# Relation-coefficient matmuls moved to bf16 parts, with the start-up loads, the transpose banks and the PE and DVE order around them rearranged

A Trainium2 kernel in raw Bass, reviewed for correctness before it was run.

## The reference

~~~python
import numpy as np
import jax
import jax.numpy as jnp
def _softmax(x, axis=-1):
    return jax.nn.softmax(x, axis=axis)
def _gelu(x):
    return jax.nn.gelu(x, approximate=True)
def _silu(x):
    return jax.nn.silu(x)
def _sigmoid(x):
    return jax.nn.sigmoid(x)
def _layernorm(x, axis=-1, eps=1e-05):
    m = jnp.mean(x, axis=axis, keepdims=True)
    v = jnp.var(x, axis=axis, keepdims=True)
    return (x - m) / jnp.sqrt(v + eps)
def _scatter_add(tgt, idx, src, axis=0):
    return tgt.at[idx].add(src)
def _segment_sum(src, seg, n):
    return jax.ops.segment_sum(src, seg, n)
kernel_name = 'mk_gnn_resnorm_d2_gnn_r32_7c126a'
def setup_inputs(seed: int=0):
    np.random.seed(seed)
    _w = jnp.asarray
    def _rec_inputs():
        import jax
        import jax.numpy as jnp
        _gk = jax.random.key(seed)
        x = -0.000202 + 1 * jax.random.normal(jax.random.fold_in(_gk, 1), (3125, 128), jnp.float32)
        _s = jax.random.randint(jax.random.fold_in(_gk, 2), (25000,), 0, 3125, jnp.int32)
        _d = jax.random.randint(jax.random.fold_in(_gk, 3), (25000,), 0, 3125, jnp.int32)
        _loop = jnp.arange(3125, dtype=jnp.int32)
        src = jnp.concatenate([_s, _d, _loop])
        dst = jnp.concatenate([_d, _s, _loop])
        _o = jnp.argsort(dst, stable=True)
        src = src[_o]
        dst = dst[_o]
        edge_type_32 = jax.random.randint(jax.random.fold_in(_gk, 13), (53125,), 0, 32, jnp.int32)
        edge_weight1 = jax.random.uniform(jax.random.fold_in(_gk, 14), (53125, 1), jnp.float32, 0.0, 0.999998)
        return (x, src, dst, edge_type_32, edge_weight1)
    x, src, dst, edge_type_32, edge_weight1 = _rec_inputs()
    def _L0_gnn_setup():
        import jax, jax.numpy as jnp
        import numpy as np
        N_NODES = 50000
        N_EDGES = 25000
        IN_DIM = 128
        HID_DIM = 128
        BN_EPS = 1e-05
        key = jax.random.key(seed)
        ks = jax.random.split(key, 7)
        x = jax.random.normal(ks[0], (N_NODES, IN_DIM), dtype=jnp.float32)
        edge_index = jax.random.randint(ks[1], (2, N_EDGES), 0, N_NODES, dtype=jnp.int32)
        edge_attr = jax.random.uniform(ks[2], (N_EDGES, 1), dtype=jnp.float32)
        W = jax.random.normal(ks[3], (IN_DIM, HID_DIM), dtype=jnp.float32) / np.sqrt(IN_DIM)
        b = jnp.zeros((HID_DIM,), dtype=jnp.float32)
        gamma = jnp.ones((HID_DIM,), dtype=jnp.float32)
        beta = jnp.zeros((HID_DIM,), dtype=jnp.float32)
        return {'x': x, 'edge_index': edge_index, 'edge_attr': edge_attr, 'W': W, 'b': b, 'gamma': gamma, 'beta': beta}
    _L0_gnn_all = _L0_gnn_setup()
    _L0_gnn_in = {k: v for k, v in _L0_gnn_all.items() if k in ('W', 'b', 'gamma', 'beta')}
    del _L0_gnn_all
    def _L1_gnn_setup():
        import jax, jax.numpy as jnp
        import numpy as np
        N_NODES = 50000
        N_EDGES = 15625
        IN_FEAT = 128
        OUT_FEAT = 128
        NUM_RELS = 32
        NUM_BASES = 8
        key = jax.random.key(seed)
        ks = jax.random.split(key, 8)
        h = jax.random.normal(ks[0], (N_NODES, IN_FEAT), dtype=jnp.float32)
        src = jax.random.randint(ks[1], (N_EDGES,), 0, N_NODES, dtype=jnp.int32)
        dst = jax.random.randint(ks[2], (N_EDGES,), 0, N_NODES, dtype=jnp.int32)
        etype = jax.random.randint(ks[3], (N_EDGES,), 0, NUM_RELS, dtype=jnp.int32)
        norm = jax.random.uniform(ks[4], (N_EDGES, 1), dtype=jnp.float32)
        weight = jax.random.normal(ks[5], (NUM_BASES, IN_FEAT, OUT_FEAT), dtype=jnp.float32) * 0.05
        w_comp = jax.random.normal(ks[6], (NUM_RELS, NUM_BASES), dtype=jnp.float32) * 0.3
        bias_param = jax.random.normal(ks[7], (OUT_FEAT,), dtype=jnp.float32) * 0.05
        return {'h': h, 'src': src, 'dst': dst, 'etype': etype, 'norm': norm, 'weight': weight, 'w_comp': w_comp, 'bias_param': bias_param}
    _L1_gnn_all = _L1_gnn_setup()
    _L1_gnn_in = {k: v for k, v in _L1_gnn_all.items() if k in ('weight', 'w_comp', 'bias_param')}
    del _L1_gnn_all
    return {'x': x, 'src': src, 'dst': dst, 'edge_type_32': edge_type_32, 'edge_weight1': edge_weight1, 'L0_gnn_W': _L0_gnn_in['W'], 'L0_gnn_b': _L0_gnn_in['b'], 'L0_gnn_gamma': _L0_gnn_in['gamma'], 'L0_gnn_beta': _L0_gnn_in['beta'], 'L1_gnn_weight': _L1_gnn_in['weight'], 'L1_gnn_w_comp': _L1_gnn_in['w_comp'], 'L1_gnn_bias_param': _L1_gnn_in['bias_param']}
def reference(x, src, dst, edge_type_32, edge_weight1, L0_gnn_W, L0_gnn_b, L0_gnn_gamma, L0_gnn_beta, L1_gnn_weight, L1_gnn_w_comp, L1_gnn_bias_param):
    import jax
    import jax.numpy as jnp
    def _L0_gnn_ref(x, edge_index, edge_attr, W, b, gamma, beta):
        import jax, jax.numpy as jnp
        import numpy as np
        N_NODES = 50000
        N_EDGES = 25000
        IN_DIM = 128
        HID_DIM = 128
        BN_EPS = 1e-05
        n = x.shape[0]
        loop = jnp.arange(n, dtype=edge_index.dtype)
        src = jnp.concatenate([edge_index[0], loop])
        dst = jnp.concatenate([edge_index[1], loop])
        deg = jax.ops.segment_sum(jnp.ones_like(dst, dtype=x.dtype), dst, num_segments=n)
        dinv = jnp.where(deg > 0, jax.lax.rsqrt(deg), 0.0)
        norm = dinv[src] * dinv[dst]
        h = x @ W
        msg = h[src] * norm[:, None]
        agg = jax.ops.segment_sum(msg, dst, num_segments=n) + b
        y = jax.nn.relu(agg)
        mean = jnp.mean(y, axis=0)
        var = jnp.var(y, axis=0)
        return gamma * (y - mean) * jax.lax.rsqrt(var + BN_EPS) + beta
    def _L1_gnn_ref(h, src, dst, etype, norm, weight, w_comp, bias_param):
        import jax, jax.numpy as jnp
        import numpy as np
        N_NODES = 50000
        N_EDGES = 15625
        IN_FEAT = 128
        OUT_FEAT = 128
        NUM_RELS = 32
        NUM_BASES = 8
        hsrc = h[src]
        coef = w_comp[etype]
        msg = jnp.zeros((hsrc.shape[0], weight.shape[2]), dtype=h.dtype)
        for b in range(weight.shape[0]):
            msg = msg + hsrc @ weight[b] * coef[:, b][:, None]
        msg = msg * norm
        node_repr = jax.ops.segment_sum(msg, dst, num_segments=h.shape[0])
        node_repr = node_repr + bias_param
        return jax.nn.relu(node_repr)
    edge_index = jnp.stack([src, dst])
    x = _layernorm(x + _L0_gnn_ref(x, edge_index, edge_weight1, L0_gnn_W, L0_gnn_b, L0_gnn_gamma, L0_gnn_beta), axis=-1)
    x = _layernorm(x + _L1_gnn_ref(x, src, dst, edge_type_32, edge_weight1, L1_gnn_weight, L1_gnn_w_comp, L1_gnn_bias_param), axis=-1)
    return x
_drawn_inputs = setup_inputs
def setup_inputs(seed=0):
    import zlib
    import numpy as np
    out = dict(_drawn_inputs(seed))
    spreads = {'L0_gnn_b': (0.0, 0.1), 'L0_gnn_gamma': (1.0, 0.2), 'L0_gnn_beta': (0.0, 0.1)}
    factors = {}
    for name, (base, spread) in spreads.items():
        noise = np.random.default_rng([zlib.crc32(name.encode()), seed]).standard_normal(out[name].shape)
        drawn = base * np.exp(spread * noise) if base else spread * noise
        out[name] = jnp.asarray(drawn.astype(out[name].dtype))
    for name, factor in factors.items():
        out[name] = (out[name] * factor).astype(out[name].dtype)
    return out
~~~

## The kernel before

This version passed the check below.

Parts that the change does not touch are left out, as marked.

~~~python
from contextlib import ExitStack
import concourse.bass as bass
import numpy as np
from concourse import mybir
F32 = mybir.dt.float32
BF16 = mybir.dt.bfloat16
FP16 = mybir.dt.float16
I32 = mybir.dt.int32
ALU = mybir.AluOpType
ACT = mybir.ActivationFunctionType
AX_X = mybir.AxisListType.X
P = 128
EPS = 1e-5
def gnn_kernel(nc, x, src, dst, etype, eweight, w0, b0, gamma, beta, w1, wcomp, b1, out, xs_dram, x1_dram):
    N, D = x.shape
    E = src.shape[0]
    K = w1.shape[0]
    R = wcomp.shape[0]
    assert D == P
    TILES = -(-E // P)
    UNIT = 32
    TILES = -(-TILES // UNIT) * UNIT
    HB = -(-N // P)
    NTAIL = N - (HB - 1) * P
    NPAD = HB * P
    WIN = 12
    LAST_BASE = NPAD - WIN
    PASSES = -(-N // WIN) + 1
    KEYS = HB * WIN
    BATCH = 18
    GB = 8
    NB = TILES // (BATCH + GB)
    DENSE = NB * BATCH
    BW = BATCH * WIN
    TG = -(-TILES // P)
    TLAST = TILES - (TG - 1) * P
    FULL_ROWS = E // P - (TG - 1) * P
    REST = E % P
    HALF = 8
    RING = 2 * HALF
    QUAD = 4
    NQ = RING // QUAD
    RINGS = TILES // RING
    STEPS = RINGS + 1
    GROUPS = P // R
    GT = TILES // GROUPS
    CT = 8
    CHUNKS = GT // CT
    CW = CT * GROUPS * K
    TYPE_SLOTS = 3
    EARLY = 9
    X1_PARTS = 3
    QH = -(-HB // 4)
# ... lines 54 to 56 left out
    with ExitStack() as ctx:
        def sb(name, shape, dt):
            return ctx.enter_context(nc.sbuf_tensor(name, shape, dt))
        def ps(name, shape, dt=F32):
            return ctx.enter_context(nc.psum_tensor(name, shape, dt))
        def sem(name):
            return ctx.enter_context(nc.semaphore(name))
# ... lines 64 to 71 left out
        rel_id = sb("rel_id", [P, 1], F32)
        X = sb("X", [P, HB, D], F32)
        W0 = sb("W0", [P, D], F32)
        W1 = sb("W1", [P, K, D], F32)
        beta_all = sb("beta_all", [P, D], F32)
        b0_col = sb("b0_col", [P, 1], F32)
        gamma_col = sb("gamma_col", [P, 1], F32)
        b1_col = sb("b1_col", [P, 1], F32)
        wblk = sb("wblk", [P, GROUPS, K], F32)
        ew_t = sb("ew_t", [P, TG, P], F32)
        base_t = sb("base_t", [P, TG], F32)
        max_t = sb("max_t", [P, TG], F32)
        rel = sb("rel", [P, TILES], F32)
        relw = sb("relw", [P, TILES], F32)
        ew = sb("ew", [P, TILES], F32)
        src_i = sb("src_i", [P, TILES + RING], I32)
        ohw = sb("ohw", [P, TILES, WIN], BF16)
        zeros = sb("zeros", [P, P], BF16)
        base_row0 = sb("base_row0", [1, TG * P], F32)
# ... lines 91 to 100 left out
        OHS = 2 * BATCH
# ... lines 102 to 104 left out
        sum1 = late[:, 0:NPAD]
        def inside(space, at, dt, *dims):
            words = -(-int(np.prod(dims)) * (4 if dt in (F32, I32) else 2) // 4)
            assert at + words <= space.shape[1]
# ... lines 109 to 119 left out
        keys_room = sb("keys_room", [P, OHS * KEYS // 2], F32)
        oh_key, at = inside(keys_room, 0, BF16, OHS, KEYS)
        G, at = inside(keys_room, 0, F32, RING, D)
        ITEMS = TG * WIN
        hist_lo = oh_key[:, :, :].rearrange("p s k -> p (s k)")[:, 0:ITEMS * P].rearrange("p (q n) -> p q n", n=P)
        Y_all = sb("Y", [P, HB * D], F32)
        Y = Y_all[:, :].rearrange("p (h f) -> p h f", h=HB)
        sum0b = Y_all[:, :]
        hist_blk, at = inside(Y_all, 0, BF16, ITEMS, HB)
        rel_half = sb("rel_half", [P, TG * P], FP16)
        is_node, at = inside(sum0, 0, BF16, WIN, TG, P)
        room = sb("room", [P, max((TYPE_SLOTS + 2) * CT * P, BATCH * WIN * HB)], F32)
        types, at = inside(room, 0, I32, TYPE_SLOTS, CT * P)
        oh_type, at = inside(room, at, F32, 2, CT * P)
        counts, at = inside(room, 0, BF16, 2, HB, BW)
        S, at = inside(room, 0, F32, RING, K, WIN)
        dst_ti, at = inside(Xs_all, 0, I32, TG, P)
        src_ti, at = inside(Xs_all, at, I32, TG, P)
        dst_t, at = inside(Xs_all, at, F32, TG, P)
        src_t, at = inside(Xs_all, at, F32, TG, P)
        rel_t, at = inside(Xs_all, at, F32, TG, P)
        idx = sb("idx", [P, 2, HALF], I32)
        tables = sb("tables", [P, 5 * (TILES + ITEMS)], F32)
        keylo, at = inside(tables, 0, F32, 2, TILES)
        src_hi, at = inside(tables, at, F32, TILES)
        valid, at = inside(tables, at, F32, TILES)
        int_a, at = inside(tables, at, I32, TILES)
        node_cnt, at = inside(tables, at, F32, ITEMS)
        node_i, at = inside(tables, at, I32, ITEMS)
        node_bits, at = inside(tables, at, I32, ITEMS)
        node_lo, at = inside(tables, at, F32, ITEMS)
        node_hi, at = inside(tables, at, F32, ITEMS)
        by_basis, at = inside(late, NPAD, F32, K, RING * WIN)
        stats = sb("stats", [P, HB, 6], F32)
        mv = sb("mv", [P, HB, 2], F32)
        rstd = sb("rstd", [P, HB], F32)
        shift = sb("shift", [P, HB], F32)
        bn_mv = sb("bn_mv", [P, 2], F32)
        bn_scale = sb("bn_scale", [P, 1], F32)
        bn_shift = sb("bn_shift", [P, 1], F32)
        eps_c = sb("eps_c", [P, 1], F32)
        ring_ps = [ps(f"ring_ps{i}", [P, 512]) for i in range(4)]
        z_ps = [ps(f"z_ps{i}", [P, 512]) for i in range(2)]
        misc = [ps(f"misc{i}", [P, 512]) for i in range(2)]
        coef_ps = [z_ps[0], ring_ps[3]]
        back_ps = [misc[0], misc[1], z_ps[0], z_ps[1]]
        s_iota = sem("s_iota")
        s_const = sem("s_const")
        s_pad = sem("s_pad")
        s_ldst = sem("s_ldst")
        s_lsrc = sem("s_lsrc")
        s_lew = sem("s_lew")
        s_lx = sem("s_lx")
        s_lw = sem("s_lw")
        s_types = [sem(f"s_types{i}") for i in range(TYPE_SLOTS)]
        s_dve = sem("s_dve")
# ... lines 176 to 219 left out
        s_back = sem("s_back")
        s_relu = sem("s_relu")
        s_g0 = [sem(f"s_g0_{i}") for i in range(2 * GB)]
        s_stagei = sem("s_stagei")
        s_xsst = sem("s_xsst")
        s_zero = sem("s_zero")
        s_dbc = sem("s_dbc")
        s_stat = sem("s_stat")
        s_edges = sem("s_edges")
        s_merge = sem("s_merge")
        s_bnorm = sem("s_bnorm")
        s_dbcmm = sem("s_dbcmm")
        s_xbeta = sem("s_xbeta")
        s_froot = sem("s_froot")
        s_fshift = sem("s_fshift")
        def passes(eng):
            eng.wait_ge(s_prep, 1)
            return eng.value_load(npass_i[0:1, 0:1], min_val=1, max_val=PASSES)
        halves = (slice(0, (HB + 1) // 2), slice((HB + 1) // 2, HB))
# ... lines 239 to 247 left out
                    a[full + FULL_ROWS * P:E].rearrange("(t p) -> t p", t=1))
        block = ctx.enter_context(nc.Block())
        @block.sync
        def _(sp):
            def load_edges(tile, a, signal):
                main, rows, rest = edges_by_tile(a)
                sp.dma_start(tile[:, 0:TG - 1, :], main).then_inc(signal, 16)
                sp.dma_start(tile[0:FULL_ROWS, TG - 1, :], rows).then_inc(signal, 16)
                sp.dma_start(tile[FULL_ROWS:FULL_ROWS + 1, TG - 1, 0:REST], rest).then_inc(signal, 16)
            sp.wait_ge(s_pad, 1)
            load_edges(dst_ti, dst, s_ldst)
            load_edges(src_ti, src, s_lsrc)
            load_edges(ew_t, eweight.rearrange("e o -> (e o)"), s_lew)
            sp.wait_ge(s_pad, 2)
            for c in range(CHUNKS):
                if c >= TYPE_SLOTS:
                    sp.wait_ge(s_oht, c - TYPE_SLOTS + 1)
                for g in range(GROUPS):
                    e0 = (g * GT + c * CT) * P
                    n = min(CT * P, E - e0)
                    sp.dma_start(types[g * R:(g + 1) * R, c % TYPE_SLOTS, 0:n],
                                 etype[e0:e0 + n].partition_broadcast(R)).then_inc(s_types[c % TYPE_SLOTS], 16)
            words = Xparts[:, :, :, :].rearrange("p h i f -> p h (i f)").bitcast(F32)
            sp.wait_ge(s_act, 4)
            sp.wait_ge(s_xs, 5)
            mid = halves[0].stop
            sp.dma_start(xs_dram[0:mid * P, :].rearrange("(h p) f -> p h f", p=P),
                         words[:, 0:mid, :]).then_inc(s_xsst, 16)
            sp.wait_ge(s_xs, 6)
            sp.dma_start(xs_dram[mid * P:(HB - 1) * P, :].rearrange("(h p) f -> p h f", p=P),
                         words[:, mid:HB - 1, :]).then_inc(s_xsst, 16)
            sp.dma_start(xs_dram[(HB - 1) * P:N, :], words[0:NTAIL, HB - 1, :]).then_inc(s_xsst, 16)
            for part in range(X1_PARTS):
                h0, h1 = part * (HB - 1) // X1_PARTS, (part + 1) * (HB - 1) // X1_PARTS
                sp.wait_ge(s_x1, h1)
                sp.dma_start(x1_dram[h0 * P:h1 * P, :].rearrange("(h p) f -> p h f", p=P),
                             Xs[:, h0:h1, :]).then_inc(s_x1st, 16)
            sp.wait_ge(s_x1, HB)
            sp.dma_start(x1_dram[(HB - 1) * P:N, :], Xs[0:NTAIL, HB - 1, :]).then_inc(s_x1st, 16)
            for h in range(HB):
                sp.wait_ge(s_outr, h + 1)
                n = block_rows(h)
                sp.dma_start(out[h * P:h * P + n, :], Y[0:n, h, :]).then_inc(s_out, 16)
            sp.wait_ge(s_out, 16 * HB)
        @block.gpsimd
        def _(pool):
            g = nc.gpsimd
            g.memset(dst_ti[:, TG - 1, :], -1)
            g.memset(src_ti[:, TG - 1, :], 0)
            g.memset(ew_t[:, TG - 1, :], 0.0).then_inc(s_pad, 1)
            g.memset(types[:, :, :], 0).then_inc(s_pad, 1)
            g.memset(X[:, HB - 1, :], 0.0)
            g.memset(wblk[:, :, :], 0.0).then_inc(s_pad, 1)
            g.memset(ones[:, :], 1.0)
            g.memset(zeros[:, :], 0.0)
            g.memset(ident[:, :], 0.0).then_inc(s_iota, 1)
            pool.wait_ge(s_iota, 1)
            g.affine_select(out=ident[:, :], in_=ident[:, :], compare_op=ALU.not_equal, fill=1.0, base=0,
                            pattern=[[-1, P]], channel_multiplier=1)
            g.memset(eps_c[:, :], EPS)
            imprecise = dict(allow_small_or_imprecise_dtypes=True)
            g.iota(iota_row[:, :], [[1, P]], base=0, channel_multiplier=0, **imprecise)
            g.iota(iota_keys[:, :], [[1, KEYS]], base=1, channel_multiplier=0, **imprecise)
            g.iota(iota_blk[:, :], [[1, HB]], base=0, channel_multiplier=0, **imprecise)
            g.iota(iota_win[:, :], [[1, WIN]], base=0, channel_multiplier=0, **imprecise)
            g.iota(win_ends[:, :], [[WIN, PASSES]], base=WIN, channel_multiplier=0, **imprecise)
            g.iota(part_id[:, :], [[0, 1]], base=0, channel_multiplier=1).then_inc(s_const, 1)
            pool.wait_ge(s_relid, 1)
            for c in range(CHUNKS):
                pool.wait_ge(s_types[c % TYPE_SLOTS], 16 * GROUPS * (c // TYPE_SLOTS + 1))
                if c >= 2:
                    pool.wait_ge(s_cmm, c - 1)
                g.tensor_scalar(oh_type[:, c % 2, :], types[:, c % TYPE_SLOTS, :], rel_id[:, :], None,
                                ALU.is_equal).then_inc(s_oht, 1)
            n_pass = passes(pool)
            def stage_keys(w, m, b):
                pool.wait_ge(s_oh, (w * NB + m + 1) * BATCH)
                pool.sem_inc(s_turn)
                g.tensor_copy(stage0[:, b, :, :], keylo[:, :, bass.ds(m * BATCH, BATCH)]).then_inc(s_stage0, 1)
            def gather0(w, m, b):
                pool.wait_ge(s_stagei, w * NB + m + 1)
                pool.sem_inc(s_turn)
                for j in range(GB):
                    q = b * GB + j
                    g.indirect_dma_start(G0w[:, q, :], None, xs_dram[:, :],
                                         bass.IndirectOffsetOnAxis(ap=idx0[:, b, j:j + 1], axis=0)
                                         ).then_inc(s_g0[q], 16)
            with pool.Fori(0, n_pass) as w:
                pool.wait_ge(s_key, w + 1)
                pool.sem_inc(s_turn)
                stage_keys(w, 0, 0)
                stage_keys(w, 1, 1)
                pool.wait_ge(s_xsst, 48)
                pool.sem_inc(s_turn)
                with pool.Fori(0, NB // 2 - 1) as i:
                    for b in range(2):
                        gather0(w, i * 2 + b, b)
                        stage_keys(w, i * 2 + (2 + b), b)
                gather0(w, NB - 2, 0)
                gather0(w, NB - 1, 1)
            pool.wait_ge(s_xs, 2)
            pool.wait_ge(s_lw, 16 * (6 + GROUPS))
            g.tensor_tensor(X[:, :, :], X[:, :, :], beta_all[:, :].unsqueeze(1).to_broadcast([P, HB, D]),
                            ALU.add).then_inc(s_xbeta, 1)
            pool.wait_ge(s_cev, CHUNKS)
            pool.wait_ge(s_ew, 1)
            g.tensor_tensor(coef[:, :, :], coef[:, :, :], ew[:, :].unsqueeze(2).to_broadcast([P, TILES, K]),
                            ALU.mult).then_inc(s_coef, 1)
            pool.wait_ge(s_x1st, 16 * (X1_PARTS + 1))
            with pool.Fori(0, n_pass) as w:
                with pool.Fori(0, TILES // RING) as i:
                    for b in range(2):
                        pool.wait_ge(s_stage1, w * (TILES // HALF) + i * 2 + b + 1)
                        pool.sem_inc(s_turn)
                        for j in range(HALF):
                            q = b * HALF + j
                            g.indirect_dma_start(G[:, q, :], None, x1_dram[:, :],
                                                 bass.IndirectOffsetOnAxis(ap=idx[:, b, j:j + 1], axis=0)
                                                 ).then_inc(s_g[q], 16)
        @block.scalar
        def _(act):
            a = nc.scalar
            act.dma_start(X[:, 0:HB - 1, :],
                          x[0:(HB - 1) * P, :].rearrange("(h p) f -> p h f", p=P)).then_inc(s_lx, 16)
            act.dma_start(W0[:, :], w0).then_inc(s_lw, 16)
            act.dma_start(W1[:, :, :], w1.rearrange("k f o -> f k o")).then_inc(s_lw, 16)
            act.dma_start(beta_all[:, :], beta.partition_broadcast(P)).then_inc(s_lw, 16)
            with nc.allow_non_contiguous_dma("three vectors, once"):
                for vec, tile in ((b0, b0_col), (gamma, gamma_col), (b1, b1_col)):
                    act.dma_start(tile[:, :], vec.rearrange("(o u) -> o u", u=1)).then_inc(s_lw, 16)
            act.wait_ge(s_pad, 3)
            act.dma_start(X[0:NTAIL, HB - 1, :], x[(HB - 1) * P:N, :]).then_inc(s_lx, 16)
            for g in range(GROUPS):
                act.dma_start(wblk[g * R:(g + 1) * R, g, :], wcomp).then_inc(s_lw, 16)
            def w_out(chunks):
                for c in chunks:
                    act.wait_ge(s_cmm, c + 1)
                    part = slice(c * CT, (c + 1) * CT)
                    a.copy(coef[:, :, :].rearrange("p (g t) k -> p g t k", g=GROUPS)[:, :, part, :],
                           coef_ps[c % 2][:, 0:CW].rearrange("p (t g k) -> p g t k", g=GROUPS, k=K)
                           ).then_inc(s_cev, 1)
            act.wait_ge(s_tr, 3)
            a.copy(relw[:, :], ring_ps[0][:, 0:TILES])
            a.copy(rel[:, :], ring_ps[0][:, 0:TILES]).then_inc(s_edges, 1)
            a.copy(src_i[:, TILES:TILES + RING], ring_ps[1][:, 0:RING]).then_inc(s_edges, 1)
            a.copy(src_i[:, 0:TILES], ring_ps[1][:, 0:TILES]).then_inc(s_edges, 1)
            act.wait_ge(s_tr, 4)
            a.copy(ew[:, :], ring_ps[2][:, 0:TILES]).then_inc(s_ew, 1)
            w_out(range(EARLY))
            n_pass = passes(act)
            act.wait_ge(s_histmm, n_pass * ITEMS + ITEMS)
            a.activation(dinv[:, :], misc[1][:, 0:HB], ACT.Sqrt, bias=ones[:, 0:1]).then_inc(s_deg, 1)
            w_out(range(EARLY, EARLY + 1))
            for part in range(2):
                for half, hs in enumerate(halves):
                    act.wait_ge(s_xs, part * 2 + half + 1)
                    a.copy(Xp[part][:, hs, :], (Xs, Y)[part][:, hs, :]).then_inc(s_act, 1)
                if part == 0:
                    w_out(range(EARLY + 1, CHUNKS - 1))
            w_out(range(CHUNKS - 1, CHUNKS))
            for q in range(QH):
                hs, cols = four(q)
                act.wait_ge(s_xT, q + 1)
                a.copy(sum0[:, cols], z_ps[q % 2][:, 0:cols.stop - cols.start]).then_inc(s_xTc, 1)
            act.wait_ge(s_xTc, QH)
            act.wait_ge(s_xs, 6)
            a.activation(sum0b, sum0[:, :], ACT.Identity, scale=0.0).then_inc(s_zero, 1)
            act.sem_inc(s_cnt, 4)
            def stage_tiles(w, m, b):
                act.wait_ge(s_z, w * NB + m + 1)
                at = m * GB + DENSE
                a.copy(idx0[:, b, :], src_i[:, bass.ds(at, GB)])
                a.copy(ohw0[:, b, :, :], ohw[:, bass.ds(at, GB), :]).then_inc(s_stagei, 1)
            def counts_out(w, m, b):
                act.wait_ge(s_z, w * NB + m + 1)
                for j in range(BATCH):
                    act.wait_ge(s_cnt_mm, (w * NB + m) * BATCH + (OHS + j + 1))
                    a.copy(counts[:, b, :, j * WIN:(j + 1) * WIN],
                           ring_ps[(b * BATCH + j) % 4][:, 0:KEYS].rearrange("p (h j) -> p h j", j=WIN)
                           ).then_inc(s_cnt, 1)
            with act.Fori(0, n_pass) as w:
# ... lines 429 to 433 left out
                    counts_out(w, i * 2 + 1, 1)
                    stage_tiles(w, i * 2 + 2, 0)
                    counts_out(w, i * 2 + 2, 0)
                    stage_tiles(w, i * 2 + 3, 1)
                counts_out(w, NB - 1, 1)
            for q in range(QH):
                hs, cols = four(q)
                act.wait_ge(s_dbcmm, q + 1)
                a.copy(Xs_all[:, cols], ring_ps[q % 4][:, 0:cols.stop - cols.start]).then_inc(s_dbc, 1)
            act.wait_ge(s_lw, 16 * (6 + GROUPS))
            for q in range(QH):
                hs, cols = four(q)
                act.wait_ge(s_yev, q + 1)
                a.activation(Y_all[:, cols], Y_all[:, cols], ACT.Relu, bias=b0_col[:, :]).then_inc(s_relu, 1)
            act.wait_ge(s_bn, 1)
            a.activation(bn_scale[:, :], bn_mv[:, 1:2], ACT.Sqrt, bias=eps_c[:, :]).then_inc(s_act, 1)
            act.wait_ge(s_bn, 2)
            for q in range(QH):
                hs, cols = four(q)
                a.activation(Y_all[:, cols], Y_all[:, cols], ACT.Identity, bias=bn_shift[:, :],
                             scale=bn_scale[:, :]).then_inc(s_bnorm, 1)
            def normalise(layer, to, made):
                for q in range(QH + 1):
                    if q < QH:
                        hs, cols = four(q)
                        act.wait_ge(s_fev, layer * QH + q + 1)
                        a.activation(rstd[:, hs], mv[:, hs, 1], ACT.Sqrt, bias=eps_c[:, :]).then_inc(s_froot, 1)
                    if q > 0:
                        act.wait_ge(s_fshift, layer * QH + q)
                        for h in range(4 * q - 4, min(4 * q, HB)):
                            a.activation(to[:, h, :], Y[:, h, :], ACT.Identity, bias=shift[:, h:h + 1],
                                         scale=rstd[:, h:h + 1]).then_inc(made, 1)
            normalise(0, Xs, s_x1)
            a.activation(sum1[:, :], sum0[:, :], ACT.Identity, bias=b1_col[:, :], scale=0.0).then_inc(s_act, 1)
            act.sem_inc(s_byb, NQ)
            for b in range(2):
                a.copy(idx[:, b, :], src_i[:, b * HALF:(b + 1) * HALF]).then_inc(s_stage1, 1)
            with act.Fori(0, n_pass) as w:
                with act.Fori(0, TILES // RING) as i:
                    for q in range(NQ):
# ... lines 474 to 479 left out
                        if q % 2 == 1:
                            t0 = i * RING + (RING + (q // 2) * HALF)
                            a.copy(idx[:, q // 2, :], src_i[:, bass.ds(t0, HALF)]).then_inc(s_stage1, 1)
            normalise(1, Y, s_outr)
        @block.tensor
        def _(pe):
# ... lines 486 to 488 left out
            for k, col in ((0, base_t), (1, max_t)):
                for g in range(TG):
                    last = t.matmul(misc[k][0:1, g * P:(g + 1) * P], col[:, g:g + 1], ident[:, :],
                                    start=True, stop=True)
            last.then_inc(s_tr, 1)
            pe.wait_ge(s_lew, 48)
            pe.sem_inc(s_histmm, ITEMS)
            for k, by_tile in enumerate((rel_t, src_t, ew_t)):
                for g in range(TG):
                    n = P if g < TG - 1 else TLAST
                    last = t.transpose(ring_ps[k][:, g * P:g * P + n], by_tile[0:n, g, :], ident[0:n, 0:n])
                last.then_inc(s_tr, 1)
            def w_of_edges(chunks):
                for c in chunks:
                    pe.wait_ge(s_oht, c + 1)
                    if c >= 2:
                        pe.wait_ge(s_cev, c - 1)
                    for j in range(CT):
                        last = t.matmul(coef_ps[c % 2][:, j * GROUPS * K:(j + 1) * GROUPS * K],
                                        oh_type[:, c % 2, j * P:(j + 1) * P],
                                        wblk[:, :, :].rearrange("p g k -> p (g k)"), start=True, stop=True)
                    last.then_inc(s_cmm, 1)
            pe.wait_ge(s_lw, 16 * (6 + GROUPS))
            w_of_edges(range(EARLY))
            n_pass = passes(pe)
            t.matmul(misc[1][:, 0:HB], zeros[:, :], zeros[:, 0:HB], start=True, stop=False,
                     skip_group_check=True)
            with pe.Fori(0, n_pass) as w:
                for q in range(ITEMS):
                    pe.wait_ge(s_hist, w * ITEMS + (q + 1))
                    t.matmul(misc[1][:, 0:HB], hist_lo[:, q, :], hist_blk[:, q, :],
                             start=False, stop=False, skip_group_check=True).then_inc(s_histmm, 1)
            w_of_edges(range(EARLY, CHUNKS))
            pe.wait_ge(s_cev, CHUNKS)
            pe.wait_ge(s_xs, 2)
            for q in range(-(-HB // 4)):
                if q >= 2:
                    pe.wait_ge(s_xTc, q - 1)
                for j in range(min(4, HB - 4 * q)):
                    last = t.transpose(z_ps[q % 2][:, j * P:(j + 1) * P], Xs[:, 4 * q + j, :], ident[:, :])
                last.then_inc(s_xT, 1)
            pe.wait_ge(s_xTc, -(-HB // 4))
            pe.sem_inc(s_cnt_mm, OHS)
            pe.sem_inc(s_z, 2)
            pe.sem_inc(s_mm, RING)
            def count(m, b, j):
                if j % 4 == 0:
                    pe.wait_ge(s_oh, m * BATCH + (OHS + min(j + 4, BATCH)))
                if j % 2 == 0:
                    pe.wait_ge(s_cnt, m * BATCH + (j + 2))
                t.matmul(ring_ps[(b * BATCH + j) % 4][:, 0:KEYS], oh_src[:, b * BATCH + j, :],
                         oh_key[:, b * BATCH + j, :], start=True, stop=True).then_inc(s_cnt_mm, 1)
            def aggregate(m, b, j, turn):
                if j == 0:
                    pe.wait_ge(s_cnt, m * BATCH + (4 + BATCH))
                    pe.wait_ge(s_zadd, m * 2 + 2)
                for q in range(j * 3 * HB // BATCH, (j + 1) * 3 * HB // BATCH):
                    last = t.matmul(z_ps[b][:, 0:BW], Xp[q % 3][:, q // 3, :], counts[:, b, q // 3, :],
                                    start=(q == 0), stop=(q == 3 * HB - 1))
                if j == 0:
# ... lines 549 to 554 left out
                if j == BATCH - 1:
                    last.then_inc(s_z, 1)
            def step(m, b, turn):
                count(m + 1, 1 - b, 0)
                count(m + 1, 1 - b, 1)
                for j in range(BATCH):
                    aggregate(m, b, j, turn)
                    if j + 2 < BATCH:
                        count(m + 1, 1 - b, j + 2)
            pe.wait_ge(s_cev, CHUNKS)
            pe.wait_ge(s_ew, 1)
            pe.wait_ge(s_act, 4)
# ... lines 567 to 577 left out
            pe.wait_ge(s_cnt, n_pass * (NB * BATCH) + 4)
            for q in range(QH):
                hs, cols = four(q)
                if q >= 4:
                    pe.wait_ge(s_dbc, q - 3)
                for j in range(hs.stop - hs.start):
                    last = t.matmul(ring_ps[q % 4][:, j * P:(j + 1) * P],
                                    dinv[:, hs.start + j:hs.start + j + 1].to_broadcast([P, P]), ident[:, :],
                                    start=True, stop=True)
                last.then_inc(s_dbcmm, 1)
            pe.wait_ge(s_dbc, QH)
            for q in range(QH):
                hs, cols = four(q)
                pe.wait_ge(s_merge, q + 1)
                if q >= 4:
                    pe.wait_ge(s_yev, q - 3)
                t.matmul(ring_ps[q % 4][:, 0:cols.stop - cols.start], W0[:, :], sum0[:, cols],
                         start=True, stop=True).then_inc(s_y, 1)
            def back(layer, by_feature, ready):
                for q in range(QH):
                    hs, cols = four(q)
                    n = layer * QH + q
                    if ready:
                        pe.wait_ge(ready, q + 1)
                    if n >= 4:
                        pe.wait_ge(s_radd, n - 3)
                    for j in range(hs.stop - hs.start):
                        at = cols.start + j * P
                        last = t.transpose(back_ps[n % 4][:, j * P:(j + 1) * P], by_feature[:, at:at + P], ident[:, :])
                    last.then_inc(s_back, 1)
            back(0, Y_all, s_bnorm)
            pe.sem_inc(s_r, 1)
            def tiles_of(w, i, quads):
                for q in quads:
# ... lines 612 to 614 left out
                    for j in range(q * QUAD, (q + 1) * QUAD):
                        pe.wait_ge(s_g[j], (w * RINGS + i) * 16 + 16)
                        at = (j - q * QUAD) * K * WIN
                        t.matmul(ring_ps[q][:, at:at + K * WIN], G[:, j, :],
                                 S[:, j, :, :].rearrange("p k j -> p (k j)"),
                                 start=True, stop=True).then_inc(s_mm, 1)
            def through_bases(w, i, step, quads, bank):
                pe.wait_ge(s_byb, (w * RINGS + i) * NQ + (NQ + quads.stop))
                pe.wait_ge(s_add, w * STEPS + step + 1)
                cols = slice(quads.start * QUAD * WIN, quads.stop * QUAD * WIN)
                for k in range(K):
                    last = t.matmul(z_ps[bank][:, cols], W1[:, k, :], by_basis[:, k, cols],
                                    start=(k == 0), stop=(k == K - 1))
                last.then_inc(s_r, 1)
            whole, first, second = range(NQ), range(NQ // 2), range(NQ // 2, NQ)
            with pe.Fori(0, n_pass) as w:
# ... lines 631 to 640 left out
        def _(dve):
# ... lines 642 to 668 left out
            last = v.tensor_copy(src_t[:, :, :], src_ti[:, :, :])
            last.then_inc(s_tab, 1)
            dve.wait_ge(s_tr, 1)
            v.tensor_copy(base_i[:, :], misc[0][0:1, :])
# ... lines 673 to 782 left out
            done(v.tensor_copy(src_hi[:, :], int_a[:, :]))
            for half, hs in enumerate(halves):
                dve.wait_ge(s_act, half + 1)
                v.tensor_tensor(Y[:, hs, :], Xs[:, hs, :], Xp[0][:, hs, :], ALU.subtract).then_inc(s_xs, 1)
            make_keys()
            for half, hs in enumerate(halves):
                dve.wait_ge(s_act, 2 + half + 1)
                v.tensor_tensor(Xp[2][:, hs, :], Y[:, hs, :], Xp[1][:, hs, :], ALU.subtract).then_inc(s_xs, 1)
            dve.sem_inc(s_zadd, 4)
            dve.wait_ge(s_zero, 1)
            dve.sem_inc(s_oh, OHS)
            dve.wait_ge(s_xTc, -(-HB // 4))
            with dve.Fori(0, n_pass) as w:
                one_hots(w * NB, 0)
                one_hots(w * NB + 1, 1)
                one_hots(w * NB + 2, 0)
                with dve.Fori(0, (NB - 4) // 2) as i:
                    one_hots(w * NB + i * 2 + 3, 1, add_batch(w, i, 0))
                    one_hots(w * NB + i * 2 + 4, 0, add_batch(w, i, 1))
                one_hots(w * NB + NB - 1, 1, add_batch(w, (NB - 4) // 2, 0))
                for m in range(NB - 3, NB):
                    add = add_batch(w, m // 2, m % 2)
                    for j in range(BATCH):
                        add(j)
                    if m == NB - 3:
                        dve.wait_ge(s_stage0, w * NB + NB)
# ... lines 809 to 817 left out
            for q in range(QH):
                hs, cols = four(q)
                v.tensor_tensor(sum0[:, cols], sum0[:, cols], sum0b[:, cols], ALU.add).then_inc(s_merge, 1)
            dve.wait_ge(s_merge, QH)
            for q in range(QH + 1):
                if q < QH:
                    hs, cols = four(q)
                    dve.wait_ge(s_dbc, q + 1)
                    dve.wait_ge(s_y, q + 1)
                    v.tensor_tensor(Y_all[:, cols], ring_ps[q % 4][:, 0:cols.stop - cols.start], Xs_all[:, cols],
                                    ALU.mult).then_inc(s_yev, 1)
                if q > 0:
                    hs, cols = four(q - 1)
                    dve.wait_ge(s_relu, q)
                    last = v.bn_stats(stats[:, q - 1, :], Y_all[:, cols.start:min(cols.stop, N)])
            done(last)
            v.bn_aggr(bn_mv[:, :], stats[:, 0:QH, :].rearrange("p q s -> p (q s)")).then_inc(s_bn, 1)
            dve.wait_ge(s_bn, 1)
            dve.wait_ge(s_act, 4 + 1)
            dve.wait_ge(s_lw, 16 * (6 + GROUPS))
            done(v.reciprocal(bn_scale[:, :], bn_scale[:, :]))
            done(v.tensor_tensor(bn_scale[:, :], bn_scale[:, :], gamma_col[:, :], ALU.mult))
            v.scalar_tensor_tensor(bn_shift[:, :], bn_mv[:, 0:1], -1.0, bn_scale[:, :], ALU.mult,
                                   ALU.mult).then_inc(s_bn, 1)
            def residual(layer, add):
                for q in range(QH + 2):
                    n = layer * QH + q
                    if q < QH:
                        hs, cols = four(q)
                        dve.wait_ge(s_back, n + 1)
                        add(back_ps[n % 4][:, 0:cols.stop - cols.start].rearrange("p (h f) -> p h f", f=D),
                            hs).then_inc(s_radd, 1)
                    if 0 < q <= QH:
                        hs, cols = four(q - 1)
                        dve.wait_ge(s_stat, n)
                        for h in range(hs.start, hs.stop):
                            last = v.bn_aggr(mv[:, h, :], stats[:, h, :])
                        last.then_inc(s_fev, 1)
                    if q < QH:
                        hs, cols = four(q)
                        dve.wait_ge(s_radd, n + 1)
                        for h in range(hs.start, hs.stop):
                            last = v.bn_stats(stats[:, h, :], Y[:, h, :])
                        last.then_inc(s_stat, 1)
                    if q > 1:
                        hs, cols = four(q - 2)
# ... lines 864 to 916 left out
_INS = ['x', 'src', 'dst', 'edge_type_32', 'edge_weight1', 'L0_gnn_W', 'L0_gnn_b', 'L0_gnn_gamma',
        'L0_gnn_beta', 'L1_gnn_weight', 'L1_gnn_w_comp', 'L1_gnn_bias_param']
_OUTS = [((3125, 128), 'float32')]
def kernel(**inputs):
# ... lines 921 to 926 left out
    for name in _INS:
        a = _np.ascontiguousarray(inputs[name])
        arrays[f"in_{name}_dram"] = a
        args.append(nc.dram_tensor(f"in_{name}_dram", a.shape, _mybir.dt.from_np(a.dtype), kind="ExternalInput").ap())
    for i, (shape, dtype) in enumerate(_OUTS):
        dt = _mybir.dt.from_np(_np.dtype(dtype))
        args.append(nc.dram_tensor(f"out_{i}_dram", shape, dt, kind="ExternalOutput").ap())
    args.append(nc.dram_tensor("xs_dram", (3125, 192), _mybir.dt.float32, kind="Internal").ap())
    args.append(nc.dram_tensor("x1_dram", _OUTS[0][0], _mybir.dt.float32, kind="Internal").ap())
# ... lines 936 to 940 left out
~~~

## The change

The per-edge relation coefficients come from a one-hot matmul against a block matrix of `wcomp`. The change makes that matmul bf16 by splitting `wblk` exactly into three bf16 parts on GpSimd and accumulating three products in PSUM. `wcomp` is loaded first, on its own semaphore, so the coefficient work can start early. The feature transposes get their own banks (`xT_ps`), so PE can run them before the last two coefficient chunks. DVE can also build its first one-hots before it waits for the transposes.

~~~diff
--- before.py
+++ after.py
@@ -77,8 +77,9 @@
         b0_col = sb("b0_col", [P, 1], F32)
         gamma_col = sb("gamma_col", [P, 1], F32)
         b1_col = sb("b1_col", [P, 1], F32)
         wblk = sb("wblk", [P, GROUPS, K], F32)
+        wparts = sb("wparts", [P, 3, GROUPS * K], BF16)
         ew_t = sb("ew_t", [P, TG, P], F32)
         base_t = sb("base_t", [P, TG], F32)
         max_t = sb("max_t", [P, TG], F32)
         rel = sb("rel", [P, TILES], F32)
@@ -129,9 +130,9 @@
         rel_half = sb("rel_half", [P, TG * P], FP16)
         is_node, at = inside(sum0, 0, BF16, WIN, TG, P)
         room = sb("room", [P, max((TYPE_SLOTS + 2) * CT * P, BATCH * WIN * HB)], F32)
         types, at = inside(room, 0, I32, TYPE_SLOTS, CT * P)
-        oh_type, at = inside(room, at, F32, 2, CT * P)
+        oh_type, at = inside(room, at, BF16, 2, CT * P)
         counts, at = inside(room, 0, BF16, 2, HB, BW)
         S, at = inside(room, 0, F32, RING, K, WIN)
         dst_ti, at = inside(Xs_all, 0, I32, TG, P)
         src_ti, at = inside(Xs_all, at, I32, TG, P)
@@ -161,8 +162,9 @@
         ring_ps = [ps(f"ring_ps{i}", [P, 512]) for i in range(4)]
         z_ps = [ps(f"z_ps{i}", [P, 512]) for i in range(2)]
         misc = [ps(f"misc{i}", [P, 512]) for i in range(2)]
         coef_ps = [z_ps[0], ring_ps[3]]
+        xT_ps = [misc[0], z_ps[1]]
         back_ps = [misc[0], misc[1], z_ps[0], z_ps[1]]
         s_iota = sem("s_iota")
         s_const = sem("s_const")
         s_pad = sem("s_pad")
@@ -225,8 +227,10 @@
         s_zero = sem("s_zero")
         s_dbc = sem("s_dbc")
         s_stat = sem("s_stat")
         s_edges = sem("s_edges")
+        s_lwc = sem("s_lwc")
+        s_wparts = sem("s_wparts")
         s_merge = sem("s_merge")
         s_bnorm = sem("s_bnorm")
         s_dbcmm = sem("s_dbcmm")
         s_xbeta = sem("s_xbeta")
@@ -253,13 +257,13 @@
                 main, rows, rest = edges_by_tile(a)
                 sp.dma_start(tile[:, 0:TG - 1, :], main).then_inc(signal, 16)
                 sp.dma_start(tile[0:FULL_ROWS, TG - 1, :], rows).then_inc(signal, 16)
                 sp.dma_start(tile[FULL_ROWS:FULL_ROWS + 1, TG - 1, 0:REST], rest).then_inc(signal, 16)
-            sp.wait_ge(s_pad, 1)
+            sp.wait_ge(s_pad, 2)
             load_edges(dst_ti, dst, s_ldst)
             load_edges(src_ti, src, s_lsrc)
             load_edges(ew_t, eweight.rearrange("e o -> (e o)"), s_lew)
-            sp.wait_ge(s_pad, 2)
+            sp.wait_ge(s_pad, 3)
             for c in range(CHUNKS):
                 if c >= TYPE_SLOTS:
                     sp.wait_ge(s_oht, c - TYPE_SLOTS + 1)
                 for g in range(GROUPS):
@@ -291,14 +295,14 @@
             sp.wait_ge(s_out, 16 * HB)
         @block.gpsimd
         def _(pool):
             g = nc.gpsimd
+            g.memset(wblk[:, :, :], 0.0).then_inc(s_pad, 1)
             g.memset(dst_ti[:, TG - 1, :], -1)
             g.memset(src_ti[:, TG - 1, :], 0)
             g.memset(ew_t[:, TG - 1, :], 0.0).then_inc(s_pad, 1)
             g.memset(types[:, :, :], 0).then_inc(s_pad, 1)
-            g.memset(X[:, HB - 1, :], 0.0)
-            g.memset(wblk[:, :, :], 0.0).then_inc(s_pad, 1)
+            g.memset(X[:, HB - 1, :], 0.0).then_inc(s_pad, 1)
             g.memset(ones[:, :], 1.0)
             g.memset(zeros[:, :], 0.0)
             g.memset(ident[:, :], 0.0).then_inc(s_iota, 1)
             pool.wait_ge(s_iota, 1)
@@ -311,8 +315,16 @@
             g.iota(iota_blk[:, :], [[1, HB]], base=0, channel_multiplier=0, **imprecise)
             g.iota(iota_win[:, :], [[1, WIN]], base=0, channel_multiplier=0, **imprecise)
             g.iota(win_ends[:, :], [[WIN, PASSES]], base=WIN, channel_multiplier=0, **imprecise)
             g.iota(part_id[:, :], [[0, 1]], base=0, channel_multiplier=1).then_inc(s_const, 1)
+            pool.wait_ge(s_lwc, 16 * GROUPS)
+            rest = wblk[:, :, :].rearrange("p g k -> p (g k)")
+            for k in range(3):
+                g.tensor_copy(wparts[:, k, :], rest).then_inc(s_wparts, 1)
+                pool.wait_ge(s_wparts, 2 * k + 1)
+                if k < 2:
+                    g.tensor_tensor(rest, rest, wparts[:, k, :], ALU.subtract).then_inc(s_wparts, 1)
+                    pool.wait_ge(s_wparts, 2 * k + 2)
             pool.wait_ge(s_relid, 1)
             for c in range(CHUNKS):
                 pool.wait_ge(s_types[c % TYPE_SLOTS], 16 * GROUPS * (c // TYPE_SLOTS + 1))
                 if c >= 2:
@@ -345,9 +357,9 @@
                         stage_keys(w, i * 2 + (2 + b), b)
                 gather0(w, NB - 2, 0)
                 gather0(w, NB - 1, 1)
             pool.wait_ge(s_xs, 2)
-            pool.wait_ge(s_lw, 16 * (6 + GROUPS))
+            pool.wait_ge(s_lw, 16 * 6)
             g.tensor_tensor(X[:, :, :], X[:, :, :], beta_all[:, :].unsqueeze(1).to_broadcast([P, HB, D]),
                             ALU.add).then_inc(s_xbeta, 1)
             pool.wait_ge(s_cev, CHUNKS)
             pool.wait_ge(s_ew, 1)
@@ -366,20 +378,21 @@
                                                  ).then_inc(s_g[q], 16)
         @block.scalar
         def _(act):
             a = nc.scalar
+            act.wait_ge(s_pad, 1)
+            for g in range(GROUPS):
+                act.dma_start(wblk[g * R:(g + 1) * R, g, :], wcomp).then_inc(s_lwc, 16)
             act.dma_start(X[:, 0:HB - 1, :],
                           x[0:(HB - 1) * P, :].rearrange("(h p) f -> p h f", p=P)).then_inc(s_lx, 16)
             act.dma_start(W0[:, :], w0).then_inc(s_lw, 16)
             act.dma_start(W1[:, :, :], w1.rearrange("k f o -> f k o")).then_inc(s_lw, 16)
             act.dma_start(beta_all[:, :], beta.partition_broadcast(P)).then_inc(s_lw, 16)
             with nc.allow_non_contiguous_dma("three vectors, once"):
                 for vec, tile in ((b0, b0_col), (gamma, gamma_col), (b1, b1_col)):
                     act.dma_start(tile[:, :], vec.rearrange("(o u) -> o u", u=1)).then_inc(s_lw, 16)
-            act.wait_ge(s_pad, 3)
+            act.wait_ge(s_pad, 4)
             act.dma_start(X[0:NTAIL, HB - 1, :], x[(HB - 1) * P:N, :]).then_inc(s_lx, 16)
-            for g in range(GROUPS):
-                act.dma_start(wblk[g * R:(g + 1) * R, g, :], wcomp).then_inc(s_lw, 16)
             def w_out(chunks):
                 for c in chunks:
                     act.wait_ge(s_cmm, c + 1)
                     part = slice(c * CT, (c + 1) * CT)
@@ -407,9 +420,9 @@
             w_out(range(CHUNKS - 1, CHUNKS))
             for q in range(QH):
                 hs, cols = four(q)
                 act.wait_ge(s_xT, q + 1)
-                a.copy(sum0[:, cols], z_ps[q % 2][:, 0:cols.stop - cols.start]).then_inc(s_xTc, 1)
+                a.copy(sum0[:, cols], xT_ps[q % 2][:, 0:cols.stop - cols.start]).then_inc(s_xTc, 1)
             act.wait_ge(s_xTc, QH)
             act.wait_ge(s_xs, 6)
             a.activation(sum0b, sum0[:, :], ACT.Identity, scale=0.0).then_inc(s_zero, 1)
             act.sem_inc(s_cnt, 4)
@@ -439,9 +452,9 @@
             for q in range(QH):
                 hs, cols = four(q)
                 act.wait_ge(s_dbcmm, q + 1)
                 a.copy(Xs_all[:, cols], ring_ps[q % 4][:, 0:cols.stop - cols.start]).then_inc(s_dbc, 1)
-            act.wait_ge(s_lw, 16 * (6 + GROUPS))
+            act.wait_ge(s_lw, 16 * 6)
             for q in range(QH):
                 hs, cols = four(q)
                 act.wait_ge(s_yev, q + 1)
                 a.activation(Y_all[:, cols], Y_all[:, cols], ACT.Relu, bias=b0_col[:, :]).then_inc(s_relu, 1)
@@ -503,13 +516,14 @@
                     pe.wait_ge(s_oht, c + 1)
                     if c >= 2:
                         pe.wait_ge(s_cev, c - 1)
                     for j in range(CT):
-                        last = t.matmul(coef_ps[c % 2][:, j * GROUPS * K:(j + 1) * GROUPS * K],
-                                        oh_type[:, c % 2, j * P:(j + 1) * P],
-                                        wblk[:, :, :].rearrange("p g k -> p (g k)"), start=True, stop=True)
+                        for k in range(3):
+                            last = t.matmul(coef_ps[c % 2][:, j * GROUPS * K:(j + 1) * GROUPS * K],
+                                            oh_type[:, c % 2, j * P:(j + 1) * P], wparts[:, k, :],
+                                            start=(k == 0), stop=(k == 2))
                     last.then_inc(s_cmm, 1)
-            pe.wait_ge(s_lw, 16 * (6 + GROUPS))
+            pe.wait_ge(s_wparts, 5)
             w_of_edges(range(EARLY))
             n_pass = passes(pe)
             t.matmul(misc[1][:, 0:HB], zeros[:, :], zeros[:, 0:HB], start=True, stop=False,
                      skip_group_check=True)
@@ -517,17 +531,17 @@
                 for q in range(ITEMS):
                     pe.wait_ge(s_hist, w * ITEMS + (q + 1))
                     t.matmul(misc[1][:, 0:HB], hist_lo[:, q, :], hist_blk[:, q, :],
                              start=False, stop=False, skip_group_check=True).then_inc(s_histmm, 1)
-            w_of_edges(range(EARLY, CHUNKS))
-            pe.wait_ge(s_cev, CHUNKS)
+            w_of_edges(range(EARLY, CHUNKS - 2))
             pe.wait_ge(s_xs, 2)
             for q in range(-(-HB // 4)):
                 if q >= 2:
                     pe.wait_ge(s_xTc, q - 1)
                 for j in range(min(4, HB - 4 * q)):
-                    last = t.transpose(z_ps[q % 2][:, j * P:(j + 1) * P], Xs[:, 4 * q + j, :], ident[:, :])
+                    last = t.transpose(xT_ps[q % 2][:, j * P:(j + 1) * P], Xs[:, 4 * q + j, :], ident[:, :])
                 last.then_inc(s_xT, 1)
+            w_of_edges(range(CHUNKS - 2, CHUNKS))
             pe.wait_ge(s_xTc, -(-HB // 4))
             pe.sem_inc(s_cnt_mm, OHS)
             pe.sem_inc(s_z, 2)
             pe.sem_inc(s_mm, RING)
@@ -584,8 +598,9 @@
                     last = t.matmul(ring_ps[q % 4][:, j * P:(j + 1) * P],
                                     dinv[:, hs.start + j:hs.start + j + 1].to_broadcast([P, P]), ident[:, :],
                                     start=True, stop=True)
                 last.then_inc(s_dbcmm, 1)
+            pe.wait_ge(s_lw, 16 * 6)
             pe.wait_ge(s_dbc, QH)
             for q in range(QH):
                 hs, cols = four(q)
                 pe.wait_ge(s_merge, q + 1)
@@ -788,15 +803,16 @@
             for half, hs in enumerate(halves):
                 dve.wait_ge(s_act, 2 + half + 1)
                 v.tensor_tensor(Xp[2][:, hs, :], Y[:, hs, :], Xp[1][:, hs, :], ALU.subtract).then_inc(s_xs, 1)
             dve.sem_inc(s_zadd, 4)
-            dve.wait_ge(s_zero, 1)
             dve.sem_inc(s_oh, OHS)
-            dve.wait_ge(s_xTc, -(-HB // 4))
             with dve.Fori(0, n_pass) as w:
                 one_hots(w * NB, 0)
                 one_hots(w * NB + 1, 1)
                 one_hots(w * NB + 2, 0)
+                dve.wait_ge(s_zero, 1)
+                dve.wait_ge(s_xTc, QH)
+                dve.sem_inc(s_turn)
                 with dve.Fori(0, (NB - 4) // 2) as i:
                     one_hots(w * NB + i * 2 + 3, 1, add_batch(w, i, 0))
                     one_hots(w * NB + i * 2 + 4, 0, add_batch(w, i, 1))
                 one_hots(w * NB + NB - 1, 1, add_batch(w, (NB - 4) // 2, 0))
@@ -833,9 +849,9 @@
             done(last)
             v.bn_aggr(bn_mv[:, :], stats[:, 0:QH, :].rearrange("p q s -> p (q s)")).then_inc(s_bn, 1)
             dve.wait_ge(s_bn, 1)
             dve.wait_ge(s_act, 4 + 1)
-            dve.wait_ge(s_lw, 16 * (6 + GROUPS))
+            dve.wait_ge(s_lw, 16 * 6)
             done(v.reciprocal(bn_scale[:, :], bn_scale[:, :]))
             done(v.tensor_tensor(bn_scale[:, :], bn_scale[:, :], gamma_col[:, :], ALU.mult))
             v.scalar_tensor_tensor(bn_shift[:, :], bn_mv[:, 0:1], -1.0, bn_scale[:, :], ALU.mult,
                                    ALU.mult).then_inc(s_bn, 1)
~~~

## The check

The check is the build for the chip, then a run in the instruction-level simulator with its race detector on. The run must end, and the outputs must be finite and agree with the reference within bounds. The ways it can end:

A. it passes
B. a data race: two accesses to the same memory (SBUF, PSUM or DRAM) that nothing orders, a PSUM bank conflict among them
C. a semaphore race: a wait that different increments can meet, or an increment or clear that is not ordered with a wait and can change what the wait sees
D. deadlock or hang: instructions wait on each other for ever, whether the build finds the cycle, the simulator stops, or the run times out
E. NaN or inf turns up in an output or on the way
F. wrong values: finite, but they differ from the reference by more than the check allows
G. a read of memory that was never written or still holds another tile's data, or an access out of bounds
H. the build refuses the kernel: no space, an operand or instruction that the hardware rules do not allow, or a check of the builder such as low-precision accumulation
I. the chip stops the program with an error

## The review, before the run

The sizes are HB=25, QH=7, CHUNKS=13, EARLY=9, GROUPS=4.

**Least trusted: the new PE order against the unchanged ACT order.**

PE now runs chunks 0..8, the histogram, and `w_of_edges(range(EARLY, CHUNKS - 2))`, which is chunks 9 and 10. It then runs all seven transpose groups, and only after them `w_of_edges(range(CHUNKS - 2, CHUNKS))`, chunks 11 and 12. From q=2 on, a transpose group needs `pe.wait_ge(s_xTc, q - 1)`, which is s_xTc >= 1 at q=2.

The only visible increments of `s_xTc` are ACT's copies `a.copy(sum0[:, cols], xT_ps[q % 2]...)`. In ACT's program they come after these steps:
- `w_out(range(EARLY, EARLY + 1))` is chunk 9.
- The two `Xp[0]` copies follow.
- `w_out(range(EARLY + 1, CHUNKS - 1))` is chunks 10 and 11.
- The two `Xp[1]` copies follow.
- `w_out(range(CHUNKS - 1, CHUNKS))` is chunk 12.

The diff does not move any of these.

Tracing it through:
1. After chunk 10, `s_cmm` is 11. PE passes `s_xs >= 2`, transposes q=0 into `misc[0]` and q=1 into `z_ps[1]`, then stops at q=2 for s_xTc >= 1.
2. ACT evacuates chunks 9 and 10, so `s_cev` is 11. For chunk 11 it stops at `act.wait_ge(s_cmm, c + 1)`, which is s_cmm >= 12.
3. The twelfth `s_cmm` increment is chunk 11's, which PE issues only after q=6.

Each engine waits for an instruction that lies behind the other's wait. Two banks allow two groups in flight and there are seven, so the cycle cannot be avoided.

The old order had no such cycle, because all chunks were issued before the first transpose. DVE then stalls on `s_act >= 3`, and GpSimd on later semaphores. No data value or pass count affects this.

**Checked and found safe before that point**
- `s_pad`: wblk gives 1, ew_t gives 2 (after dst and src), types gives 3, X gives 4. The waits 1 (wblk DMA), 2 (edges), 3 (types) and 4 (X tail) match.
- `s_lwc`: four DMAs give 64, and the wait is `16 * GROUPS`. `s_lw` now has six DMAs, and every visible wait says `16 * 6`.
- `s_wparts`: copy 1, subtract 2, copy 3, subtract 4, copy 5. Each step is waited for before the next, and PE waits for 5. Every read and rewrite of `rest` is therefore ordered.
- `oh_type` in bf16 takes 1024 words at word 3072 of `room`, inside its 5400. Its slots are still guarded by `s_cmm` and `s_oht`.
- `misc[0]`: the earlier base rows are read by DVE's `base_i` copy, which precedes the `s_xs` increments PE waits for. `misc[1]` keeps the histogram, and `z_ps[1]` has no earlier visible user.
- Coefficient banks: even chunks use `z_ps[0]` and odd ones `ring_ps[3]`, guarded by `s_cev >= c - 1`. The transposes no longer touch either.
- Accumulation: each j runs its three matmuls back to back with `start=(k == 0)`. The next start clears only the written-bits, as the Trainium skill's page "PSUM — Partial Sum Buffer" states, so finished columns keep their data.
- Numerics: 0/1 one-hots are exact in bf16, and three bf16 parts carry about 24 bits of `wcomp`.
- Early DVE one-hots overwrite `hist_lo` in `keys_room`. The degree step appears to put them after the histogram, though the intervening lines are not shown.
- SBUF grows by 192 bytes per partition. The total cannot be fully counted from the shown lines, so a small risk remains.

**Chances:** A 2%, B 2%, C 1%, D 92%, E 0%, F 1%, G 0%, H 2%, I 0%.

Forecast: D.

## The result

The version deadlocked.

~~~text
DeadlockException: Deadlock detected!
simulate(): machine quiescent with 52 timeline(s) still parked — deadlock:
  core 0 I-126: parked on SemWait { wait: SyncWait { sync_type: semaphore, id: 123, ant_name: Some("s_act"), wait_mode: sem_ge_imm, wait_value: Some(4), wait_reg: None }, receive_overhead_ns: 0 }
  core 0 I-1747: parked on DeviceAcquire { device: Engine { engine: PE, component: WAIT_STAGE }, role: OTHER, parts: DeviceParts { mask: 65535, mode: 0 } }
  core 0 I-1747: parked on SemWait { wait: SyncWait { sync_type: semaphore, id: 126, ant_name: Some("s_xTc"), wait_mode: sem_ge_imm, wait_value: Some(1), wait_reg: None }, receive_overhead_ns: 29 }
  core 0 I-1748: parked on DeviceAcquire { device: Engine { engine: PE, component: WAIT_STAGE }, role: OTHER, parts: DeviceParts { mask: 65535, mode: 0 } }
  core 0 I-1749: parked on DeviceAcquire { device: Engine { engine: PE, component: WAIT_STAGE }, role: OTHER, parts: DeviceParts { mask: 65535, mode: 0 } }
  core 0 I-1750: parked on DeviceAcquire { device: Engine { engine: PE, component: WAIT_STAGE }, role: OTHER, parts: DeviceParts { mask: 65535, mode: 0 } }
  core 0 I-1752: parked on DeviceAcquire { device: Engine { engine: PE, component: WAIT_STAGE }, role: OTHER, parts: DeviceParts { mask: 65535, mode: 0 } }
  core 0 I-1753: parked on DeviceAcquire { device: Engine { engine: PE, component: WAIT_STAGE }, role: OTHER, parts: DeviceParts { mask: 65535, mode: 0 } }
  core 0 I-1754: parked on DeviceAcquire { device: Engine { engine: PE, component: WAIT_STAGE }, role: OTHER, parts: DeviceParts { mask: 65535, mode: 0 } }
  core 0 I-1755: parked on DeviceAcquire { device: Engine { engine: PE, component: WAIT_STAGE }, role: OTHER, parts: DeviceParts { mask: 65535, mode: 0 } }
  core 0 I-1765: parked on DeviceAcquire { device: Engine { engine: PE, component: WAIT_STAGE }, role: OTHER, parts: DeviceParts { mask: 65535, mode: 0 }
~~~

## The repair

A later version passed the same check. Against the failing version:

~~~diff
--- before.py
+++ after.py
@@ -411,23 +411,23 @@
             act.wait_ge(s_histmm, n_pass * ITEMS + ITEMS)
             a.activation(dinv[:, :], misc[1][:, 0:HB], ACT.Sqrt, bias=ones[:, 0:1]).then_inc(s_deg, 1)
             w_out(range(EARLY, EARLY + 1))
             for part in range(2):
                 for half, hs in enumerate(halves):
                     act.wait_ge(s_xs, part * 2 + half + 1)
                     a.copy(Xp[part][:, hs, :], (Xs, Y)[part][:, hs, :]).then_inc(s_act, 1)
                 if part == 0:
                     w_out(range(EARLY + 1, CHUNKS - 1))
-            w_out(range(CHUNKS - 1, CHUNKS))
             for q in range(QH):
                 hs, cols = four(q)
                 act.wait_ge(s_xT, q + 1)
                 a.copy(sum0[:, cols], xT_ps[q % 2][:, 0:cols.stop - cols.start]).then_inc(s_xTc, 1)
+            w_out(range(CHUNKS - 1, CHUNKS))
             act.wait_ge(s_xTc, QH)
             act.wait_ge(s_xs, 6)
             a.activation(sum0b, sum0[:, :], ACT.Identity, scale=0.0).then_inc(s_zero, 1)
             act.sem_inc(s_cnt, 4)
             def stage_tiles(w, m, b):
                 act.wait_ge(s_z, w * NB + m + 1)
                 at = m * GB + DENSE
                 a.copy(idx0[:, b, :], src_i[:, bass.ds(at, GB)])
                 a.copy(ohw0[:, b, :, :], ohw[:, bass.ds(at, GB), :]).then_inc(s_stagei, 1)
@@ -526,27 +526,27 @@
             w_of_edges(range(EARLY))
             n_pass = passes(pe)
             t.matmul(misc[1][:, 0:HB], zeros[:, :], zeros[:, 0:HB], start=True, stop=False,
                      skip_group_check=True)
             with pe.Fori(0, n_pass) as w:
                 for q in range(ITEMS):
                     pe.wait_ge(s_hist, w * ITEMS + (q + 1))
                     t.matmul(misc[1][:, 0:HB], hist_lo[:, q, :], hist_blk[:, q, :],
                              start=False, stop=False, skip_group_check=True).then_inc(s_histmm, 1)
-            w_of_edges(range(EARLY, CHUNKS - 2))
+            w_of_edges(range(EARLY, CHUNKS - 1))
             pe.wait_ge(s_xs, 2)
             for q in range(-(-HB // 4)):
                 if q >= 2:
                     pe.wait_ge(s_xTc, q - 1)
                 for j in range(min(4, HB - 4 * q)):
                     last = t.transpose(xT_ps[q % 2][:, j * P:(j + 1) * P], Xs[:, 4 * q + j, :], ident[:, :])
                 last.then_inc(s_xT, 1)
-            w_of_edges(range(CHUNKS - 2, CHUNKS))
+            w_of_edges(range(CHUNKS - 1, CHUNKS))
             pe.wait_ge(s_xTc, -(-HB // 4))
             pe.sem_inc(s_cnt_mm, OHS)
             pe.sem_inc(s_z, 2)
             pe.sem_inc(s_mm, RING)
             def count(m, b, j):
                 if j % 4 == 0:
                     pe.wait_ge(s_oh, m * BATCH + (OHS + min(j + 4, BATCH)))
                 if j % 2 == 0:
                     pe.wait_ge(s_cnt, m * BATCH + (j + 2))
~~~

## Which parts matter

Each of these was run through the same check:

- only the part of the repair at lines 420 to 420 (from `w_out(range(CHUNKS - 1, CHUNKS))`) of the failing version: deadlocked, as before
- only the part of the repair at lines 425 to 425 (from `act.wait_ge(s_xTc, QH)`) of the failing version: deadlocked, as before
- only the part of the repair at lines 535 to 535 (from `w_of_edges(range(EARLY, CHUNKS - 2))`) of the failing version: deadlocked, as before
- only the part of the repair at lines 543 to 543 (from `w_of_edges(range(CHUNKS - 2, CHUNKS))`) of the failing version: deadlocked, as before
- the repair without its part at lines 420 to 420 (from `w_out(range(CHUNKS - 1, CHUNKS))`) of the failing version: deadlocked, as before
- the repair without its part at lines 425 to 425 (from `act.wait_ge(s_xTc, QH)`) of the failing version: deadlocked, as before

## Why

**The fault.** PE and ACT go through the coefficient chunks and the transpose groups in orders that cannot be merged. With these sizes `CHUNKS` is 13, `EARLY` is 9 and `QH` is 7.

After the change PE issues chunks 0 to 8, the histogram matmuls, and chunks 9 and 10 through `w_of_edges(range(EARLY, CHUNKS - 2))`. It then issues seven transpose groups, and only then chunks 11 and 12 through `w_of_edges(range(CHUNKS - 2, CHUNKS))`. From q=2 on, each group first executes `pe.wait_ge(s_xTc, q - 1)`.

ACT's order was not changed. It evacuates chunk 9, makes the two `Xp[0]` copies, and evacuates chunks 10 and 11. Then come the two `Xp[1]` copies, `w_out(range(CHUNKS - 1, CHUNKS))` for chunk 12, and last the copies into `sum0`. Those copies are the only visible increments of `s_xTc`.

**The cycle.** After chunk 10 `s_cmm` is 11. PE issues groups q=0 and q=1 and stops at q=2, where the wait value is 1. The message shows a wait on `s_xTc` with value 1 (I-1747), with other entries queued for PE's wait stage.

ACT evacuates chunk 10 and stops for chunk 11 at `act.wait_ge(s_cmm, c + 1)`, which asks for 12. On ACT the q=0 copy that PE needs lies behind this wait. On PE the chunk 11 matmuls that ACT needs lie behind the q=2 wait.

At that point `s_act` is 2, because the `Xp[1]` copies also lie behind ACT's wait. Of the visible waits for `s_act` at 4, PE's lies behind its own stop and DVE's behind its wait for 3, so the parked one (I-126) should be SP's `sp.wait_ge(s_act, 4)`. It is a victim, not part of the cycle. The printed lines do not include ACT's wait; that half is read from the code.

**Two edges, not one.** Chunk 12 forms a second cycle behind the first, since ACT also evacuated it before the transpose copies. The runs of parts agree with this, though none isolates chunk 11:

- Only line 535 changed: PE issues chunks 9 to 11 first, so chunk 11 no longer blocks. ACT then asks for `s_cmm` at 13 before its q=0 copy, while PE stands at q=2 with 12. It deadlocked.
- The repair without line 420: the chunk 12 wait stays in front of the copies. It deadlocked the same way.
- Only 420, only 425 or only 543: chunk 11 still sits behind the transposes on PE or is never issued. Each deadlocked.
- The repair without line 425: chunk 12 is never evacuated, so `s_cev` ends at 12 and `pe.wait_ge(s_cev, CHUNKS)` can never be met. By reading, this is a different deadlock, caused by the missing increment.

**What the repair does.** Line 535 puts chunk 11 before the transposes on PE, as ACT already had it. The change at 420 and 425 moves chunk 12 behind the copies on ACT, where PE has it. Both engines now go through 9, 10, 11, the transposes, 12.

Line 543 follows from 535, so that chunk 11 is not issued twice. Leaving out only 543 was not run. By reading, the repeated chunk 11 would raise `s_cmm` to 13 before chunk 12 is computed, so ACT could evacuate `coef_ps[0]` too early.

This is a cure: the waits are unchanged and the orders agree. PE still defers one chunk. Putting all chunks back before the transposes on PE should also break the cycle (not run).

The bf16 parts, `s_lwc`, `s_wparts`, the renumbered `s_pad`, `xT_ps` and the moved DVE waits remain in the passing version and have nothing to do with the fault.

## On a chip

The chip would hang too, since each engine's wait can only be met by work behind the other engine's wait, whatever the timing. This rests on the code and on the Trainium skill's page "Debugging Trainium Hangs", which names an unsatisfiable set of semaphore waits as a cause of kernel hangs.

## The review in hindsight

The review was right in letter and in cause. The deciding step was to write out both engines' programs past the edited lines and to note of ACT that "The diff does not move any of these". It then put numbers on the stop: `s_cmm` at 11 against a wait for 12, and a wait for `s_xTc` at 1 at q=2. The message shows that PE wait value.

It listed chunk 12 in front of the transpose copies but followed only chunk 11 into a cycle. The runs show that chunk 12 is a second blocker, so moving chunk 11 alone would not have been enough. That did not affect the forecast. The places it marked safe stayed unchanged in the version that passed.

## What to carry to other kernels

When work is reordered on one engine, write down the matching order on every engine that hands semaphores back to it, and check that the two orders can be merged. A limited number of buffers turns a producer's later items into waits for its consumer, so the consumer's step for anything moved behind those items must not stand in front of the steps that free the buffers they wait for. After finding one blocking item, look for the next behind it: here fixing chunk 11 alone left chunk 12 deadlocked. When a consumer step is moved, keep its increment, since dropping it starves a later wait for the full count.
